# A change to a kernel

A Trainium2 kernel in raw Bass. Each change is traced through the code before it is run; then its result is given, and at the end why.

## The inputs

The reference program's inputs, by name, type and shape:

~~~text
x: float32 [2, 256, 64, 64]
L0_conv_gn_gamma: float32 [256]
L0_conv_gn_beta: float32 [256]
L0_conv_w_qkv: float32 [768, 256]
L0_conv_w_proj: float32 [256, 256]
L0_conv_b_proj: float32 [256]
L1_conv_W: float32 [256, 4]
L1_conv_b: float32 [256]
L2_conv_w1: float32 [64, 256]
L2_conv_bn1_g: float32 [64]
L2_conv_bn1_b: float32 [64]
L2_conv_bn1_m: float32 [64]
L2_conv_bn1_v: float32 [64]
L2_conv_woff: float32 [27, 64, 3, 3]
L2_conv_boff: float32 [27]
L2_conv_w2: float32 [64, 64, 3, 3]
L2_conv_dcn_b: float32 [64]
L2_conv_bn2_g: float32 [64]
L2_conv_bn2_b: float32 [64]
L2_conv_bn2_m: float32 [64]
L2_conv_bn2_v: float32 [64]
L2_conv_w3: float32 [256, 64]
L2_conv_bn3_g: float32 [256]
L2_conv_bn3_b: float32 [256]
L2_conv_bn3_m: float32 [256]
L2_conv_bn3_v: float32 [256]
L3_conv_gn1_g: float32 [256]
L3_conv_gn1_b: float32 [256]
L3_conv_dw1: float32 [256, 1, 7, 7]
L3_conv_pw1: float32 [18, 256, 1, 1]
L3_conv_pwb1: float32 [18]
L3_conv_w1: float32 [256, 256, 3, 3]
L3_conv_b1: float32 [256]
L3_conv_gn2_g: float32 [256]
L3_conv_gn2_b: float32 [256]
L3_conv_dw2: float32 [256, 1, 7, 7]
L3_conv_pw2: float32 [18, 256, 1, 1]
L3_conv_pwb2: float32 [18]
L3_conv_w2: float32 [256, 256, 3, 3]
L3_conv_b2: float32 [256]
~~~

## The kernel

This version passes the check below. Parts that the changes do not touch are left out, as marked.

~~~python
from contextlib import ExitStack
import numpy as np
import concourse.bass as bass
from concourse import mybir
F32, BF16, I32 = mybir.dt.float32, mybir.dt.bfloat16, mybir.dt.int32
ALU = mybir.AluOpType
ACT = mybir.ActivationFunctionType
AX = mybir.AxisListType
B, C, H, W = 2, 256, 64, 64
PIX = H * W
CH = C // 128
NT = PIX // 128
NHEAD, D = 4, 64
CB = 64
EPS = 1e-5
CHUNK = 512
NCH = PIX // CHUNK
TY = H + 2
KK = 9
PW2, PW7 = W + 2, W + 6
O2, O3 = 27, 18
NPOS = PIX // C
GN0_G, GN0_B, BN3_G, BN3_B, BN3_M, BN3_V, GN1_G, GN1_B, B1, GN2_G, GN2_B, B2 = range(12)
BN1_G, BN1_B, BN1_M, BN1_V, DCN_B, BN2_G, BN2_B, BN2_M, BN2_V = range(9)
def program(nc, x, wqkv, wproj, pos_l, pos_r, vec, vec64, w1, woff, boff, w2, w3, dw, pw, pwb, wd,
            ident, mean32, mean8, sel2, sel3, base2, base3, out):
    ctx = ExitStack()
    with ctx:
        def sb(name, shape, dt=F32):
            return ctx.enter_context(nc.sbuf_tensor(name, shape, dt))
        def sem(name):
            return ctx.enter_context(nc.semaphore(name))
        attn_dram = nc.dram_tensor("attn_scratch", (PIX, C), F32, kind="Internal").ap()
        table64 = nc.dram_tensor("corners64", (TY * TY, 4 * CB), F32, kind="Internal").ap()
        table256 = nc.dram_tensor("corners256", (TY * TY, 4 * C), F32, kind="Internal").ap()
        X = sb("X", [128, CH, PIX])
# ... lines 37 to 47 left out
        ident_s = sb("ident_s", [128, 128])
# ... lines 49 to 67 left out
        ARENA = 37000
        arena = sb("arena", [128, ARENA])
        class Carver:
            def __init__(self, start=0):
                self.at = start
            def f32(self, *dims, parts=128, dt=F32):
                n = int(np.prod(dims))
                words = n if dt != BF16 else n // 2
                view = arena[0:parts, self.at:self.at + words]
                self.at += words
                assert self.at <= ARENA, self.at
                if dt != F32:
                    view = view.bitcast(dt)
                if len(dims) > 1:
                    names = "abcd"[:len(dims)]
                    view = view.rearrange(f"p ({' '.join(names)}) -> p {' '.join(names)}",
                                          **dict(zip(names, dims)))
                return view
        att = Carver()
        QA, QB, QC, KA, KC = (att.f32(PIX, dt=BF16) for _ in range(5))
        V = att.f32(NT, C)
        S = [att.f32(PIX) for _ in range(2)]
        PT = att.f32(4, CHUNK)
        RQ = [att.f32(CHUNK) for _ in range(2)]
        RK = [att.f32(CHUNK) for _ in range(2)]
        WQK = att.f32(2, CH, 2, D)
        AO = [att.f32(D) for _ in range(2)]
        mx = [att.f32(4) for _ in range(2)]
        nmx = [att.f32(1) for _ in range(2)]
        rs = [att.f32(1) for _ in range(2)]
        rr = [att.f32(1) for _ in range(2)]
        prj = Carver()
        AOL = [prj.f32(4, C) for _ in range(2)]
        POSL = [prj.f32(2, C, parts=6) for _ in range(2)]
        AT = prj.f32(CH, CHUNK)
# ... lines 103 to 123 left out
        OUT = dcn.f32(CH, PIX)
        hole = dcn.at
        HP7 = dcn.f32(CH, PW7 * PW7)
        after = dcn.at
        WD = dcn.f32(KK, CH, C)
        WO = dcn.f32(CH, 7, 7 * O3)
# ... lines 130 to 140 left out
        SAMP = [dcn.f32(4, C) for _ in range(2)]
        ST = [dcn.f32(CH, CHUNK) for _ in range(2)]
        NG = 8
# ... lines 144 to 146 left out
        FO = OUT.rearrange("p a (n c) -> p a n c", c=CHUNK)
        ZERO = Carver().f32(4 * C)
        ps = ctx.enter_context(nc.psum_tensor("ps", [128, 8, CHUNK], F32))
        psf = ps[:, :, :].rearrange("p a b -> p (a b)")
        loaded = sem("loaded")
        dve_step = sem("dve_step")
        act_step = sem("act_step")
        pool_step = sem("pool_step")
# ... lines 155 to 158 left out
        v_ready_act = sem("v_ready_act")
        v_ready_dve = sem("v_ready_dve")
        v_free_act = sem("v_free_act")
        v_free_dve = sem("v_free_dve")
        wqk_ready = sem("wqk_ready")
        wqk_free = sem("wqk_free")
        q_ready = sem("q_ready")
        k_ready = sem("k_ready")
        q_free = sem("q_free")
        k_free = sem("k_free")
        qa_done = sem("qa_done")
        kc_done = sem("kc_done")
        rq_done = sem("rq_done")
        rk_done = sem("rk_done")
        qb_done = sem("qb_done")
        ka_done = sem("ka_done")
        score_ready = sem("score_ready")
        score_free = sem("score_free")
        max_ready = sem("max_ready")
        prob_ready = sem("prob_ready")
        tr_ready_dve = sem("tr_ready_dve")
        tr_ready_act = sem("tr_ready_act")
        pt_ready_dve = sem("pt_ready_dve")
        pt_ready_act = sem("pt_ready_act")
        out_ready = sem("out_ready")
        out_free = sem("out_free")
        out_done = sem("out_done")
# ... lines 186 to 245 left out
        ao_free = [ao_free0, ao_free1]
# ... lines 247 to 249 left out
        def chunk(n):
            return bass.ds(n * CHUNK, CHUNK)
        block = ctx.enter_context(nc.Block())
        @block.sync
        def _(sp):
# ... lines 255 to 282 left out
            def table_writes(p, n, stage, table, cc):
                sp.wait_ge(ts_ready, 1)
                sp.sem_inc(ts_ready, -1)
                rows = table.rearrange("(y x) (k c) -> y x k c", y=TY, k=4)
                for dy in range(2):
                    for dx in range(2):
                        for r in range(2):
                            dst = rows[bass.ds(8 * n + r + 1 - dy, 4, 2), 1 - dx:1 - dx + W, 2 * dy + dx, :]
                            sp.dma_start(dst.rearrange("y x c -> x y c"),
                                             stage[r * W:(r + 1) * W, :, :]).then_inc(ts_free[p], 16)
            with sp.Fori(0, B) as b:
# ... lines 294 to 308 left out
                with sp.Fori(0, NHEAD) as h:
# ... lines 310 to 316 left out
                    with sp.Fori(0, NT // 2) as t2:
                        for p in range(2):
                            sp.wait_ge(out_done, 1)
                            sp.sem_inc(out_done, -1)
                            sp.sem_inc(out_free, 1)
                            sp.dma_start(attn_dram[bass.ds((2 * t2 + p) * 128, 128), bass.ds(h * D, D)],
                                             AO[p]).then_inc(ao_free[p], 16)
                    for p in range(2):
                        sp.wait_ge(ao_free[p], 16)
                    sp.drain().then_inc(arrived, 1)
                    sp.wait_ge(arrived, 5)
# ... lines 328 to 449 left out
        def _(pool):
# ... lines 451 to 463 left out
            def inverse_root(ap):
                pool.wait_ge(root_in, 1)
                pool.sem_inc(root_in, -1)
                pool.tensor_tensor(ap, ap, minus_half[0:ap.shape[0], 0:ap.shape[1]], ALU.pow).then_inc(root_ready, 1)
# ... lines 468 to 470 left out
            with pool.Fori(0, B) as b:
# ... lines 472 to 478 left out
                with pool.Fori(0, NHEAD) as h:
                    for qk in range(2):
                        for dup in range(2):
                            pool.tensor_copy(WQK[:, qk, :, dup, :], wqkv_s[:, :, bass.ds(qk * C + h * D, D)]).then_inc(wqk_ready, 1)
                    pool.drain().then_inc(arrived, 1)
                    pool.wait_ge(go_pool, 1)
                    pool.sem_inc(go_pool, -1)
                    pool.drain().then_inc(arrived, 1)
# ... lines 487 to 490 left out
                pool.sem_inc(go_pool, -1)
                pool.memset(HP2, 0.0).then_inc(pool_step, 1)
                pool.wait_ge(pool_step, 1)
                pool.sem_inc(pool_step, -1)
                for p in range(2):
                    pool.memset(SM2[p], 0.0).then_inc(pool_step, 1)
                    pool.wait_ge(pool_step, 1)
                    pool.sem_inc(pool_step, -1)
# ... lines 499 to 564 left out
        def _(pe):
# ... lines 566 to 569 left out
            def gn_means(groups):
                pe.wait_ge(gn_stat, 1)
                pe.sem_inc(gn_stat, -1)
                mm(ps[:, 7, 0:2 * CH], groups[:, :], mv[:, :, :].rearrange("p a b -> p (a b)"),
                       start=True, stop=True).then_inc(gn_mean, 1)
# ... lines 575 to 598 left out
            with pe.Fori(0, B) as b:
# ... lines 600 to 603 left out
                for j in range(NT // 2):
                    pe.wait_ge(v_free_act if j % 2 == 0 else v_free_dve, 1)
                    pe.sem_inc(v_free_act if j % 2 == 0 else v_free_dve, -1)
# ... lines 607 to 611 left out
                    last.then_inc(v_ready_act if j % 2 == 0 else v_ready_dve, 1)
# ... lines 613 to 615 left out
                with pe.Fori(0, NHEAD) as h:
                    pe.wait_ge(wqk_ready, 4)
                    pe.sem_inc(wqk_ready, -4)
                    with pe.Fori(0, NCH // 2) as n2:
                        for p in range(2):
                            for qk in range(2):
                                pe.wait_ge((q_free, k_free)[qk], 1)
                                pe.sem_inc((q_free, k_free)[qk], -1)
                                for half in range(CH):
# ... lines 625 to 632 left out
                    def scores(t):
                        for c in range(4):
                            pe.wait_ge(score_free, 1)
                            pe.sem_inc(score_free, -1)
                            for k in range(2):
                                j = 2 * c + k
                                for q, (qs, ks) in enumerate(((QA, KA), (QB, KA), (QC, KC))):
                                    last = mm(ps[:, 2 * (c % 2) + k, :], qs[:, bass.ds(t * 128, 128)],
                                              ks[:, j * CHUNK:(j + 1) * CHUNK], start=(q == 0), stop=(q == 2))
                            last.then_inc(score_ready, 1)
                    def values(p):
                        pe.wait_ge(prob_ready, 1)
                        pe.sem_inc(prob_ready, -1)
                        pe.wait_ge(out_free, 1)
                        pe.sem_inc(out_free, -1)
                        for g in range(9):
                            if g < 8:
                                for k in range(4):
                                    last = tr(ps[:, 4 + g % 2, k * 128:(k + 1) * 128],
                                              S[p][:, (4 * g + k) * 128:(4 * g + k + 1) * 128], ident_s[:, :])
                                last.then_inc(tr_ready_act if PT_BY[g] == "act" else tr_ready_dve, 1)
                            if g > 0:
                                pe.wait_ge(pt_ready_act if PT_BY[g - 1] == "act" else pt_ready_dve, 1)
                                pe.sem_inc(pt_ready_act if PT_BY[g - 1] == "act" else pt_ready_dve, -1)
                                for k in range(4):
                                    j = 4 * (g - 1) + k
                                    last = mm(ps[:, 6 + p, 0:D], PT[:, (g - 1) % 4, k * 128:(k + 1) * 128],
                                              V[:, j, bass.ds(h * D, D)], start=(j == 0), stop=(j == NT - 1))
                        last.then_inc(out_ready, 1)
                    scores(0)
                    with pe.Fori(0, NT // 2 - 1) as t2:
                        for p in range(2):
                            scores(2 * t2 + p + 1)
                            values(p)
                    scores(NT - 1)
                    values(0)
                    values(1)
# ... lines 670 to 817 left out
        def _(act):
# ... lines 819 to 822 left out
            def offsets_out(ksize, pw_, tbuf, no):
                n = 4 * pw_
                with act.Fori(0, NCH) as blk:
                    for j in range(2):
                        act.wait_ge(t_ps, 1)
                        act.sem_inc(t_ps, -1)
                        af(tbuf[:, 4 * j:4 * j + 4, :].rearrange("p a b -> p (a b)"),
                               ps[0:ksize * no, j, 0:n], ACT.Copy).then_inc(t_ready, 1)
            with act.Fori(0, B) as b:
                act.wait_ge(scalar_in, 1)
                act.sem_inc(scalar_in, -1)
                af(X[:, 1, :], X[:, 1, :], ACT.Identity, scale=gsc[:, 1:2], bias=gbi[:, 1:2]).then_inc(act_step, 1)
                act.wait_ge(act_step, 1)
                act.sem_inc(act_step, -1)
# ... lines 837 to 839 left out
                for j in range(0, NT // 2, 2):
                    act.wait_ge(v_ready_act, 1)
                    act.sem_inc(v_ready_act, -1)
                    af(V[:, 2 * j:2 * j + 2, :].rearrange("p a b -> p (a b)"), ps[:, j % 4, :], ACT.Copy).then_inc(v_free_act, 1)
# ... lines 844 to 846 left out
                with act.Fori(0, NHEAD) as h:
                    with act.Fori(0, NCH // 2) as n2:
                        for p in range(2):
# ... lines 850 to 852 left out
                            af(QA[:, chunk(n)], ps[:, 2 * p, :], ACT.Copy).then_inc(qa_done, 1)
                            act.wait_ge(k_ready, 1)
                            act.sem_inc(k_ready, -1)
                            af(KC[:, chunk(n)], ps[:, 2 * p + 1, :], ACT.Copy).then_inc(kc_done, 1)
                            act.wait_ge(rq_done, 1)
                            act.sem_inc(rq_done, -1)
                            af(QB[:, chunk(n)], RQ[p], ACT.Copy).then_inc(qb_done, 1)
                            act.wait_ge(rk_done, 1)
                            act.sem_inc(rk_done, -1)
                            af(KA[64:128, chunk(n)], RK[p][64:128], ACT.Copy).then_inc(ka_done, 1)
# ... lines 863 to 865 left out
                    def softmax(p):
                        act.wait_ge(max_ready, 1)
                        act.sem_inc(max_ready, -1)
                        af(S[p], S[p], ACT.Exp, bias=nmx[p], accum_out=rs[p]).then_inc(prob_ready, 1)
                    def copies():
                        for g in range(8):
                            if PT_BY[g] == "act":
                                act.wait_ge(tr_ready_act, 1)
                                act.sem_inc(tr_ready_act, -1)
                                af(PT[:, g % 4, :], ps[:, 4 + g % 2, :], ACT.Copy).then_inc(pt_ready_act, 1)
                    softmax(0)
                    with act.Fori(0, NT // 2 - 1) as t2:
                        for p in range(2):
                            copies()
                            softmax(1 - p)
                    copies()
                    softmax(1)
                    copies()
# ... lines 884 to 886 left out
                with act.Fori(0, NCH // 2) as n2:
                    for p in range(2):
                        act.wait_ge(at_ps1, 1)
                        act.sem_inc(at_ps1, -1)
                        af(AT[:, 1, :], ps[:, 1, :], ACT.Copy).then_inc(at_ready1, 1)
                act.drain().then_inc(arrived, 1)
                act.wait_ge(go_act, 1)
# ... lines 894 to 937 left out
                for layer in range(2):
# ... lines 939 to 967 left out
                    with act.Fori(0, NCH // 2) as g2:
                        for p in range(2):
# ... lines 970 to 979 left out
                            if layer == 0:
                                for oh in range(CH):
# ... lines 982 to 985 left out
                                    af(OUT[:, oh, chunk(2 * g2 + p)], ps[:, 4 + 2 * p + oh, :], ACT.Identity,
                                           bias=vec_s[:, B1, oh:oh + 1]).then_inc(o_free, 1)
                    act.drain().then_inc(arrived, 1)
                    act.wait_ge(go_act, 1)
                    act.sem_inc(go_act, -1)
        @block.vector
        def _(dve):
            v = nc.vector
            dve.sem_inc(v_free_act, 2)
            dve.sem_inc(v_free_dve, 2)
# ... lines 996 to 1046 left out
            def col(i):
                return vec64_s[:, i:i + 1]
# ... lines 1049 to 1110 left out
            def offsets_in(off, base, no):
                with dve.Fori(0, NCH) as blk:
                    dve.wait_ge(off_ready, 1)
                    dve.sem_inc(off_ready, -1)
                    v.tensor_tensor(off.rearrange("p a b -> p (a b)")[:, bass.ds(blk * 4 * no, 4 * no)],
                                        ps[:, 2, 0:4 * no],
                                        base.rearrange("p a b -> p (a b)")[:, bass.ds(blk * 4 * no, 4 * no)],
                                        ALU.add).then_inc(off_free, 1)
# ... lines 1119 to 1171 left out
            with dve.Fori(0, B) as b:
# ... lines 1173 to 1175 left out
                dve.sem_inc(scalar_in, 1)
                v.tensor_scalar(X[:, 0, :], X[:, 0, :], gsc[:, 0:1], gbi[:, 0:1], ALU.mult, ALU.add).then_inc(dve_step, 1)
                dve.wait_ge(dve_step, 1)
                dve.sem_inc(dve_step, -1)
# ... lines 1180 to 1182 left out
                for j in range(1, NT // 2, 2):
                    dve.wait_ge(v_ready_dve, 1)
                    dve.sem_inc(v_ready_dve, -1)
                    v.tensor_copy(V[:, 2 * j:2 * j + 2, :].rearrange("p a b -> p (a b)"), ps[:, j % 4, :]).then_inc(v_free_dve, 1)
# ... lines 1187 to 1189 left out
                with dve.Fori(0, NHEAD) as h:
                    with dve.Fori(0, NCH // 2) as n2:
                        for p in range(2):
                            at = chunk(2 * n2 + p)
                            dve.wait_ge(qa_done, 1)
                            dve.sem_inc(qa_done, -1)
                            v.tensor_tensor(RQ[p], ps[:, 2 * p, :], QA[:, at], ALU.subtract).then_inc(rq_done, 1)
                            dve.wait_ge(kc_done, 1)
                            dve.sem_inc(kc_done, -1)
                            v.tensor_tensor(RK[p], ps[:, 2 * p + 1, :], KC[:, at], ALU.subtract).then_inc(rk_done, 1)
                            v.tensor_copy(QC[64:128, at], QA[64:128, at])
                            dve.wait_ge(qb_done, 1)
                            dve.sem_inc(qb_done, -1)
                            v.tensor_tensor(QC[0:64, at], RQ[p][0:64], QB[0:64, at], ALU.subtract).then_inc(q_free, 1)
                            v.tensor_copy(KA[0:64, at], KC[0:64, at])
                            dve.wait_ge(ka_done, 1)
                            dve.sem_inc(ka_done, -1)
                            v.tensor_tensor(KC[64:128, at], RK[p][64:128], KA[64:128, at], ALU.subtract).then_inc(k_free, 1)
# ... lines 1208 to 1210 left out
                    def maxima(p):
                        for c in range(4):
                            dve.wait_ge(score_ready, 1)
                            dve.sem_inc(score_ready, -1)
                            ins = v.tensor_scalar(S[p][:, c * 1024:(c + 1) * 1024],
                                                  psf[:, (c % 2) * 1024:(c % 2 + 1) * 1024], float(D) ** -0.5,
                                                  -3.0e38, ALU.mult, ALU.max, accum_out=mx[p][:, c:c + 1])
                            if c < 3:
                                ins.then_inc(score_free, 1)
                        ins.then_inc(dve_step, 1)
                        dve.wait_ge(dve_step, 1)
                        dve.sem_inc(dve_step, -1)
                        dve.sem_inc(score_free, 1)
                        v.tensor_reduce(nmx[p], mx[p], AX.X, ALU.max, negate=True).then_inc(max_ready, 1)
                    def copies(p):
                        for g in range(8):
                            if PT_BY[g] == "dve":
                                dve.wait_ge(tr_ready_dve, 1)
                                dve.sem_inc(tr_ready_dve, -1)
                                v.tensor_copy(PT[:, g % 4, :], ps[:, 4 + g % 2, :]).then_inc(pt_ready_dve, 1)
                        dve.wait_ge(out_ready, 1)
                        dve.sem_inc(out_ready, -1)
                        v.reciprocal(rr[p], rs[p]).then_inc(dve_step, 1)
                        dve.wait_ge(dve_step, 1)
                        dve.sem_inc(dve_step, -1)
                        dve.wait_ge(ao_free[p], 16)
                        dve.sem_inc(ao_free[p], -16)
                        v.tensor_scalar(AO[p], ps[:, 6 + p, 0:D], rr[p], None, ALU.mult).then_inc(out_done, 1)
                    maxima(0)
                    with dve.Fori(0, NT // 2 - 1) as t2:
                        for p in range(2):
                            maxima(1 - p)
                            copies(p)
                    maxima(1)
                    copies(0)
                    copies(1)
# ... lines 1247 to 1325 left out
                for layer in range(2):
# ... lines 1327 to 1354 left out
                    with dve.Fori(0, NCH // 2) as g2:
                        for p in range(2):
# ... lines 1357 to 1382 left out
                            if layer == 1:
                                for oh in range(CH):
# ... lines 1385 to 1387 left out
                                    v.scalar_tensor_tensor(OUT[:, oh, at], ps[:, 4 + 2 * p + oh, :],
                                                                vec_s[:, B2, oh:oh + 1], X[:, oh, at],
                                                                op0=ALU.add, op1=ALU.add).then_inc(dve_step, 1)
                                    dve.wait_ge(dve_step, 1)
                                    dve.sem_inc(dve_step, -1)
# ... lines 1393 to 1398 left out
PT_BY = ["dve", "dve", "act", "dve", "act", "dve", "act", "dve"]
def constants():
    ident = np.eye(128, dtype=np.float32)
    mean32 = np.kron(np.eye(4), np.full((32, 32), 1 / 32)).astype(np.float32)
    mean8 = np.kron(np.eye(16), np.full((8, 8), 1 / 8)).astype(np.float32)
    sel2 = np.zeros((3 * O2, 3, O2), np.float32)
    sel3 = np.zeros((7 * O3, 7, O3), np.float32)
    for sel, ks, no in ((sel2, 3, O2), (sel3, 7, O3)):
        for kx in range(ks):
            for o in range(no):
                sel[kx * no + o, kx, o] = 1.0
    pix = np.arange(PIX).reshape(NT, 128).T
    grid = np.zeros((128, NT, KK, 2), np.float32)
    for k in range(KK):
        grid[:, :, k, 0] = pix // W - 1 + k // 3 + 1
        grid[:, :, k, 1] = pix % W - 1 + k % 3 + 1
    base3 = grid.reshape(128, NT, O3)
    base2 = np.concatenate([base3, np.zeros((128, NT, KK), np.float32)], axis=2)
    one = np.float32(1)
    jj = np.arange(W, dtype=np.float32) / np.float32(W - 1)
    ii = np.arange(H, dtype=np.float32) / np.float32(H - 1)
    at = np.arange(C)[None, :] * NPOS + np.arange(NPOS)[:, None]
    pos = np.stack([jj[at % W], ii[at // W], one - jj[at % W], one - ii[at // W], np.ones(at.shape, np.float32)])
    return ident, mean32, mean8, sel2, sel3, base2, base3, pos.astype(np.float32)
def kernel(**a):
# ... lines 1424 to 1433 left out
    arrays = {
# ... lines 1435 to 1437 left out
        "pos_l": np.concatenate([pos, np.tile(a["L0_conv_b_proj"], (NPOS, 1))[None]], axis=0),
# ... lines 1439 to 1443 left out
        "boff": np.tile(a["L2_conv_boff"], (128, 1)),
# ... lines 1445 to 1449 left out
        "pwb": np.tile(np.stack([a["L3_conv_pwb1"], a["L3_conv_pwb2"]])[None], (128, 1, 1)),
# ... lines 1451 to 1456 left out
    args = [nc.dram_tensor(k, v.shape, mybir.dt.from_np(v.dtype), kind="ExternalInput").ap()
            for k, v in arrays.items()]
    out = nc.dram_tensor("out_y", (B, C, PIX), F32, kind="ExternalOutput").ap()
# ... lines 1460 to 1465 left out
~~~

## The check

Each version is built for the chip and then run in the instruction-level simulator with its race detector on. The run must end, and the outputs must be finite and agree with the reference within bounds. A version can fail by a data race, a semaphore race, a deadlock, NaN or inf, wrong values, a read of memory that it has not written, or a refusal by the build. The simulator fills memory that was never written with NaN and refuses most reads of bytes that still belong to an earlier tile.

## Change 1, to the kernel above

~~~diff
--- before.py
+++ after.py
@@ -2,7 +2,7 @@
 import numpy as np
 import concourse.bass as bass
 from concourse import mybir
-F32, BF16, I32 = mybir.dt.float32, mybir.dt.bfloat16, mybir.dt.int32
+F32, F16, I32 = mybir.dt.float32, mybir.dt.float16, mybir.dt.int32
 ALU = mybir.AluOpType
 ACT = mybir.ActivationFunctionType
 AX = mybir.AxisListType
@@ -19,6 +19,8 @@
 KK = 9
 PW2, PW7 = W + 2, W + 6
 O2, O3 = 27, 18
+QK_SCALE, V_SCALE = 16.0, 64.0
+LN_P_MAX = 14 * float(np.log(2.0))
 NPOS = PIX // C
 GN0_G, GN0_B, BN3_G, BN3_B, BN3_M, BN3_V, GN1_G, GN1_B, B1, GN2_G, GN2_B, B2 = range(12)
 BN1_G, BN1_B, BN1_M, BN1_V, DCN_B, BN2_G, BN2_B, BN2_M, BN2_V = range(9)
@@ -72,7 +74,7 @@
                 self.at = start
             def f32(self, *dims, parts=128, dt=F32):
                 n = int(np.prod(dims))
-                words = n if dt != BF16 else n // 2
+                words = n if dt != F16 else n // 2
                 view = arena[0:parts, self.at:self.at + words]
                 self.at += words
                 assert self.at <= ARENA, self.at
@@ -84,17 +86,18 @@
                                           **dict(zip(names, dims)))
                 return view
         att = Carver()
-        QA, QB, QC, KA, KC = (att.f32(PIX, dt=BF16) for _ in range(5))
-        V = att.f32(NT, C)
+        QA, QB, KA = (att.f32(PIX, dt=F16) for _ in range(3))
+        V = att.f32(NT * NHEAD, 2, D, dt=F16)
         S = [att.f32(PIX) for _ in range(2)]
-        PT = att.f32(4, CHUNK)
-        RQ = [att.f32(CHUNK) for _ in range(2)]
-        RK = [att.f32(CHUNK) for _ in range(2)]
+        P1 = att.f32(4, CHUNK, dt=F16)
+        P2 = att.f32(4, CHUNK, dt=F16)
         WQK = att.f32(2, CH, 2, D)
+        O1 = [att.f32(2, D) for _ in range(2)]
         AO = [att.f32(D) for _ in range(2)]
-        mx = [att.f32(4) for _ in range(2)]
+        mx = [att.f32(8) for _ in range(2)]
         nmx = [att.f32(1) for _ in range(2)]
-        rs = [att.f32(1) for _ in range(2)]
+        rs = [att.f32(4) for _ in range(2)]
+        rsum = [att.f32(1) for _ in range(2)]
         rr = [att.f32(1) for _ in range(2)]
         prj = Carver()
         AOL = [prj.f32(4, C) for _ in range(2)]
@@ -156,32 +159,27 @@
         x_loaded = sem("x_loaded")
         gn_stat = sem("gn_stat")
         gn_mean = sem("gn_mean")
-        v_ready_act = sem("v_ready_act")
-        v_ready_dve = sem("v_ready_dve")
-        v_free_act = sem("v_free_act")
-        v_free_dve = sem("v_free_dve")
+        v_ready = sem("v_ready")
+        v1_done = sem("v1_done")
+        v_free = sem("v_free")
         wqk_ready = sem("wqk_ready")
-        wqk_free = sem("wqk_free")
         q_ready = sem("q_ready")
         k_ready = sem("k_ready")
         q_free = sem("q_free")
         k_free = sem("k_free")
         qa_done = sem("qa_done")
-        kc_done = sem("kc_done")
-        rq_done = sem("rq_done")
-        rk_done = sem("rk_done")
-        qb_done = sem("qb_done")
         ka_done = sem("ka_done")
         score_ready = sem("score_ready")
         score_free = sem("score_free")
         max_ready = sem("max_ready")
         prob_ready = sem("prob_ready")
-        tr_ready_dve = sem("tr_ready_dve")
-        tr_ready_act = sem("tr_ready_act")
-        pt_ready_dve = sem("pt_ready_dve")
-        pt_ready_act = sem("pt_ready_act")
+        tr_ready = sem("tr_ready")
+        p1_ready = sem("p1_ready")
+        p2_ready = sem("p2_ready")
+        rr_ready = sem("rr_ready")
         out_ready = sem("out_ready")
         out_free = sem("out_free")
+        o1_ready = sem("o1_ready")
         out_done = sem("out_done")
         ao_free0 = sem("ao_free0")
         ao_free1 = sem("ao_free1")
@@ -318,7 +316,6 @@
                         for p in range(2):
                             sp.wait_ge(out_done, 1)
                             sp.sem_inc(out_done, -1)
-                            sp.sem_inc(out_free, 1)
                             sp.dma_start(attn_dram[bass.ds((2 * t2 + p) * 128, 128), bass.ds(h * D, D)],
                                              AO[p]).then_inc(ao_free[p], 16)
                     for p in range(2):
@@ -483,6 +480,17 @@
                     pool.drain().then_inc(arrived, 1)
                     pool.wait_ge(go_pool, 1)
                     pool.sem_inc(go_pool, -1)
+                    with pool.Fori(0, NT // 2) as t2:
+                        for p in range(2):
+                            pool.wait_ge(o1_ready, 1)
+                            pool.sem_inc(o1_ready, -1)
+                            pool.wait_ge(ao_free[p], 16)
+                            pool.sem_inc(ao_free[p], -16)
+                            pool.tensor_tensor(AO[p], O1[p][:, 0, :], O1[p][:, 1, :], ALU.add).then_inc(pool_step, 1)
+                            pool.wait_ge(pool_step, 1)
+                            pool.sem_inc(pool_step, -1)
+                            pool.sem_inc(out_free, 1)
+                            pool.tensor_scalar(AO[p], AO[p], 1.0 / V_SCALE, None, ALU.mult).then_inc(out_done, 1)
                     pool.drain().then_inc(arrived, 1)
                     pool.wait_ge(go_pool, 1)
                     pool.sem_inc(go_pool, -1)
@@ -602,14 +610,14 @@
                 pe.wait_ge(go_pe, 1)
                 pe.sem_inc(go_pe, -1)
                 for j in range(NT // 2):
-                    pe.wait_ge(v_free_act if j % 2 == 0 else v_free_dve, 1)
-                    pe.sem_inc(v_free_act if j % 2 == 0 else v_free_dve, -1)
+                    pe.wait_ge(v_free, 1)
+                    pe.sem_inc(v_free, -1)
                     for k in range(2):
                         for half in range(CH):
                             t = 2 * j + k
                             last = mm(ps[:, j % 4, k * C:(k + 1) * C], X[:, half, t * 128:(t + 1) * 128],
                                       wqkv_s[:, half, 2 * C:3 * C], start=(half == 0), stop=(half == CH - 1))
-                    last.then_inc(v_ready_act if j % 2 == 0 else v_ready_dve, 1)
+                    last.then_inc(v_ready, 1)
                 pe.drain().then_inc(arrived, 1)
                 pe.wait_ge(go_pe, 1)
                 pe.sem_inc(go_pe, -1)
@@ -630,43 +638,54 @@
                     pe.drain().then_inc(arrived, 1)
                     pe.wait_ge(go_pe, 1)
                     pe.sem_inc(go_pe, -1)
-                    def scores(t):
-                        for c in range(4):
-                            pe.wait_ge(score_free, 1)
-                            pe.sem_inc(score_free, -1)
-                            for k in range(2):
-                                j = 2 * c + k
-                                for q, (qs, ks) in enumerate(((QA, KA), (QB, KA), (QC, KC))):
-                                    last = mm(ps[:, 2 * (c % 2) + k, :], qs[:, bass.ds(t * 128, 128)],
-                                              ks[:, j * CHUNK:(j + 1) * CHUNK], start=(q == 0), stop=(q == 2))
-                            last.then_inc(score_ready, 1)
-                    def values(p):
-                        pe.wait_ge(prob_ready, 1)
-                        pe.sem_inc(prob_ready, -1)
-                        pe.wait_ge(out_free, 1)
-                        pe.sem_inc(out_free, -1)
-                        for g in range(9):
-                            if g < 8:
-                                for k in range(4):
-                                    last = tr(ps[:, 4 + g % 2, k * 128:(k + 1) * 128],
-                                              S[p][:, (4 * g + k) * 128:(4 * g + k + 1) * 128], ident_s[:, :])
-                                last.then_inc(tr_ready_act if PT_BY[g] == "act" else tr_ready_dve, 1)
-                            if g > 0:
-                                pe.wait_ge(pt_ready_act if PT_BY[g - 1] == "act" else pt_ready_dve, 1)
-                                pe.sem_inc(pt_ready_act if PT_BY[g - 1] == "act" else pt_ready_dve, -1)
-                                for k in range(4):
-                                    j = 4 * (g - 1) + k
-                                    last = mm(ps[:, 6 + p, 0:D], PT[:, (g - 1) % 4, k * 128:(k + 1) * 128],
-                                              V[:, j, bass.ds(h * D, D)], start=(j == 0), stop=(j == NT - 1))
-                        last.then_inc(out_ready, 1)
-                    scores(0)
-                    with pe.Fori(0, NT // 2 - 1) as t2:
-                        for p in range(2):
-                            scores(2 * t2 + p + 1)
-                            values(p)
-                    scores(NT - 1)
-                    values(0)
-                    values(1)
+                    def score_tile(t, g):
+                        pe.wait_ge(score_free, 1)
+                        pe.sem_inc(score_free, -1)
+                        for q, qs in enumerate((QA, QB)):
+                            last = mm(ps[:, g % 2, :], qs[:, bass.ds(t * 128, 128)],
+                                      KA[:, g * CHUNK:(g + 1) * CHUNK], start=(q == 0), stop=(q == 1))
+                        last.then_inc(score_ready, 1)
+                    def values(p, g):
+                        if g == 0:
+                            pe.wait_ge(out_free, 1)
+                            pe.sem_inc(out_free, -1)
+                        pe.wait_ge(p2_ready, 1)
+                        pe.sem_inc(p2_ready, -1)
+                        for k in range(4):
+                            j = 4 * g + k
+                            for q, part in enumerate((P1, P2)):
+                                last = mm(ps[:, 6 + p, 0:2 * D], part[:, g % 4, k * 128:(k + 1) * 128],
+                                          V[:, bass.ds(j * NHEAD + h, 1), :, :].rearrange("p o a d -> p (o a d)"),
+                                          start=(j == 0 and q == 0), stop=(j == NT - 1 and q == 1))
+                        if g == 7:
+                            last.then_inc(out_ready, 1)
+                    def slot(p, before=True, ahead=None):
+                        for g in range(8):
+                            if g % 2 == 0:
+                                pe.wait_ge(prob_ready, 1)
+                                pe.sem_inc(prob_ready, -1)
+                            for k in range(4):
+                                last = tr(ps[:, 2 + g % 4, k * 128:(k + 1) * 128],
+                                          S[p][:, (4 * g + k) * 128:(4 * g + k + 1) * 128], ident_s[:, :])
+                            last.then_inc(tr_ready, 1)
+                            if ahead is not None:
+                                score_tile(ahead, g)
+                            if g >= 2:
+                                values(p, g - 2)
+                            elif before:
+                                values(1 - p, g + 6)
+                    for t in range(2):
+                        for g in range(8):
+                            score_tile(t, g)
+                    slot(0, before=False, ahead=2)
+                    with pe.Fori(0, NT // 2 - 2) as t2:
+                        slot(1, ahead=2 * t2 + 3)
+                        slot(0, ahead=2 * t2 + 4)
+                    slot(1, ahead=NT - 1)
+                    slot(0)
+                    slot(1)
+                    values(1, 6)
+                    values(1, 7)
                     pe.drain().then_inc(arrived, 1)
                     pe.wait_ge(go_pe, 1)
                     pe.sem_inc(go_pe, -1)
@@ -837,10 +856,11 @@
                 act.drain().then_inc(arrived, 1)
                 act.wait_ge(go_act, 1)
                 act.sem_inc(go_act, -1)
-                for j in range(0, NT // 2, 2):
-                    act.wait_ge(v_ready_act, 1)
-                    act.sem_inc(v_ready_act, -1)
-                    af(V[:, 2 * j:2 * j + 2, :].rearrange("p a b -> p (a b)"), ps[:, j % 4, :], ACT.Copy).then_inc(v_free_act, 1)
+                for j in range(NT // 2):
+                    act.wait_ge(v_ready, 1)
+                    act.sem_inc(v_ready, -1)
+                    af(V[:, 2 * j * NHEAD:2 * (j + 1) * NHEAD, 0, :],
+                           ps[:, j % 4, :].rearrange("p (a d) -> p a d", d=D), ACT.Copy, scale=V_SCALE).then_inc(v1_done, 1)
                 act.drain().then_inc(arrived, 1)
                 act.wait_ge(go_act, 1)
                 act.sem_inc(go_act, -1)
@@ -850,37 +870,42 @@
                             n = 2 * n2 + p
                             act.wait_ge(q_ready, 1)
                             act.sem_inc(q_ready, -1)
-                            af(QA[:, chunk(n)], ps[:, 2 * p, :], ACT.Copy).then_inc(qa_done, 1)
+                            af(QA[:, chunk(n)], ps[:, 2 * p, :], ACT.Copy, scale=QK_SCALE).then_inc(qa_done, 1)
                             act.wait_ge(k_ready, 1)
                             act.sem_inc(k_ready, -1)
-                            af(KC[:, chunk(n)], ps[:, 2 * p + 1, :], ACT.Copy).then_inc(kc_done, 1)
-                            act.wait_ge(rq_done, 1)
-                            act.sem_inc(rq_done, -1)
-                            af(QB[:, chunk(n)], RQ[p], ACT.Copy).then_inc(qb_done, 1)
-                            act.wait_ge(rk_done, 1)
-                            act.sem_inc(rk_done, -1)
-                            af(KA[64:128, chunk(n)], RK[p][64:128], ACT.Copy).then_inc(ka_done, 1)
+                            af(KA[:, chunk(n)], ps[:, 2 * p + 1, :], ACT.Copy, scale=QK_SCALE).then_inc(ka_done, 1)
                     act.drain().then_inc(arrived, 1)
                     act.wait_ge(go_act, 1)
                     act.sem_inc(go_act, -1)
-                    def softmax(p):
-                        act.wait_ge(max_ready, 1)
-                        act.sem_inc(max_ready, -1)
-                        af(S[p], S[p], ACT.Exp, bias=nmx[p], accum_out=rs[p]).then_inc(prob_ready, 1)
-                    def copies():
+                    def softmax(p, i):
+                        if i == 0:
+                            act.wait_ge(max_ready, 1)
+                            act.sem_inc(max_ready, -1)
+                        at = slice(i * 1024, (i + 1) * 1024)
+                        af(S[p][:, at], S[p][:, at], ACT.Exp, bias=nmx[p], accum_out=rs[p][:, i:i + 1]).then_inc(prob_ready, 1)
+                    def slot(p, before=True, ahead=True):
                         for g in range(8):
-                            if PT_BY[g] == "act":
-                                act.wait_ge(tr_ready_act, 1)
-                                act.sem_inc(tr_ready_act, -1)
-                                af(PT[:, g % 4, :], ps[:, 4 + g % 2, :], ACT.Copy).then_inc(pt_ready_act, 1)
-                    softmax(0)
+                            act.wait_ge(tr_ready, 1)
+                            act.sem_inc(tr_ready, -1)
+                            af(P1[:, g % 4, :], ps[:, 2 + g % 4, :], ACT.Copy).then_inc(p1_ready, 1)
+                            if ahead and g % 2 == 0:
+                                softmax(1 - p, g // 2)
+                            if before and g == 3:
+                                output(1 - p)
+                    def output(p):
+                        act.wait_ge(rr_ready, 1)
+                        act.sem_inc(rr_ready, -1)
+                        act.wait_ge(out_ready, 1)
+                        act.sem_inc(out_ready, -1)
+                        af(O1[p].rearrange("p a d -> p (a d)"), ps[:, 6 + p, 0:2 * D], ACT.Copy, scale=rr[p]).then_inc(o1_ready, 1)
+                    for i in range(4):
+                        softmax(0, i)
+                    slot(0, before=False)
                     with act.Fori(0, NT // 2 - 1) as t2:
-                        for p in range(2):
-                            copies()
-                            softmax(1 - p)
-                    copies()
-                    softmax(1)
-                    copies()
+                        slot(1)
+                        slot(0)
+                    slot(1, ahead=False)
+                    output(1)
                     act.drain().then_inc(arrived, 1)
                     act.wait_ge(go_act, 1)
                     act.sem_inc(go_act, -1)
@@ -991,8 +1016,7 @@
         @block.vector
         def _(dve):
             v = nc.vector
-            dve.sem_inc(v_free_act, 2)
-            dve.sem_inc(v_free_dve, 2)
+            dve.sem_inc(v_free, 4)
             dve.sem_inc(q_free, 2)
             dve.sem_inc(k_free, 2)
             dve.sem_inc(score_free, 2)
@@ -1180,10 +1204,12 @@
                 dve.drain().then_inc(arrived, 1)
                 dve.wait_ge(go_dve, 1)
                 dve.sem_inc(go_dve, -1)
-                for j in range(1, NT // 2, 2):
-                    dve.wait_ge(v_ready_dve, 1)
-                    dve.sem_inc(v_ready_dve, -1)
-                    v.tensor_copy(V[:, 2 * j:2 * j + 2, :].rearrange("p a b -> p (a b)"), ps[:, j % 4, :]).then_inc(v_free_dve, 1)
+                for j in range(NT // 2):
+                    dve.wait_ge(v1_done, 1)
+                    dve.sem_inc(v1_done, -1)
+                    at = slice(2 * j * NHEAD, 2 * (j + 1) * NHEAD)
+                    v.scalar_tensor_tensor(V[:, at, 1, :], ps[:, j % 4, :].rearrange("p (a d) -> p a d", d=D),
+                                               V_SCALE, V[:, at, 0, :], op0=ALU.mult, op1=ALU.subtract).then_inc(v_free, 1)
                 dve.drain().then_inc(arrived, 1)
                 dve.wait_ge(go_dve, 1)
                 dve.sem_inc(go_dve, -1)
@@ -1193,57 +1219,51 @@
                             at = chunk(2 * n2 + p)
                             dve.wait_ge(qa_done, 1)
                             dve.sem_inc(qa_done, -1)
-                            v.tensor_tensor(RQ[p], ps[:, 2 * p, :], QA[:, at], ALU.subtract).then_inc(rq_done, 1)
-                            dve.wait_ge(kc_done, 1)
-                            dve.sem_inc(kc_done, -1)
-                            v.tensor_tensor(RK[p], ps[:, 2 * p + 1, :], KC[:, at], ALU.subtract).then_inc(rk_done, 1)
-                            v.tensor_copy(QC[64:128, at], QA[64:128, at])
-                            dve.wait_ge(qb_done, 1)
-                            dve.sem_inc(qb_done, -1)
-                            v.tensor_tensor(QC[0:64, at], RQ[p][0:64], QB[0:64, at], ALU.subtract).then_inc(q_free, 1)
-                            v.tensor_copy(KA[0:64, at], KC[0:64, at])
+                            v.scalar_tensor_tensor(QB[:, at], ps[:, 2 * p, :], QK_SCALE, QA[:, at],
+                                                       op0=ALU.mult, op1=ALU.subtract).then_inc(q_free, 1)
                             dve.wait_ge(ka_done, 1)
                             dve.sem_inc(ka_done, -1)
-                            v.tensor_tensor(KC[64:128, at], RK[p][64:128], KA[64:128, at], ALU.subtract).then_inc(k_free, 1)
+                            v.scalar_tensor_tensor(KA[64:128, at], ps[64:128, 2 * p + 1, :], QK_SCALE,
+                                                       KA[64:128, at], op0=ALU.mult, op1=ALU.subtract).then_inc(k_free, 1)
                     dve.drain().then_inc(arrived, 1)
                     dve.wait_ge(go_dve, 1)
                     dve.sem_inc(go_dve, -1)
-                    def maxima(p):
-                        for c in range(4):
-                            dve.wait_ge(score_ready, 1)
-                            dve.sem_inc(score_ready, -1)
-                            ins = v.tensor_scalar(S[p][:, c * 1024:(c + 1) * 1024],
-                                                  psf[:, (c % 2) * 1024:(c % 2 + 1) * 1024], float(D) ** -0.5,
-                                                  -3.0e38, ALU.mult, ALU.max, accum_out=mx[p][:, c:c + 1])
-                            if c < 3:
-                                ins.then_inc(score_free, 1)
-                        ins.then_inc(dve_step, 1)
+                    def score_in(p, g):
+                        dve.wait_ge(score_ready, 1)
+                        dve.sem_inc(score_ready, -1)
+                        v.tensor_scalar(S[p][:, g * CHUNK:(g + 1) * CHUNK], ps[:, g % 2, :],
+                                            float(D) ** -0.5 / QK_SCALE ** 2, -3.0e38, ALU.mult, ALU.max,
+                                            accum_out=mx[p][:, g:g + 1]).then_inc(score_free if g < 7 else dve_step, 1)
+                    def maximum(p):
                         dve.wait_ge(dve_step, 1)
                         dve.sem_inc(dve_step, -1)
                         dve.sem_inc(score_free, 1)
-                        v.tensor_reduce(nmx[p], mx[p], AX.X, ALU.max, negate=True).then_inc(max_ready, 1)
-                    def copies(p):
-                        for g in range(8):
-                            if PT_BY[g] == "dve":
-                                dve.wait_ge(tr_ready_dve, 1)
-                                dve.sem_inc(tr_ready_dve, -1)
-                                v.tensor_copy(PT[:, g % 4, :], ps[:, 4 + g % 2, :]).then_inc(pt_ready_dve, 1)
-                        dve.wait_ge(out_ready, 1)
-                        dve.sem_inc(out_ready, -1)
-                        v.reciprocal(rr[p], rs[p]).then_inc(dve_step, 1)
+                        v.tensor_reduce(nmx[p], mx[p], AX.X, ALU.max, negate=True).then_inc(dve_step, 1)
                         dve.wait_ge(dve_step, 1)
                         dve.sem_inc(dve_step, -1)
-                        dve.wait_ge(ao_free[p], 16)
-                        dve.sem_inc(ao_free[p], -16)
-                        v.tensor_scalar(AO[p], ps[:, 6 + p, 0:D], rr[p], None, ALU.mult).then_inc(out_done, 1)
-                    maxima(0)
+                        v.tensor_scalar(nmx[p], nmx[p], LN_P_MAX, None, ALU.add).then_inc(max_ready, 1)
+                    def slot(p, ahead=True):
+                        for g in range(8):
+                            if ahead:
+                                score_in(p, g)
+                            dve.wait_ge(p1_ready, 1)
+                            dve.sem_inc(p1_ready, -1)
+                            v.tensor_tensor(P2[:, g % 4, :], ps[:, 2 + g % 4, :], P1[:, g % 4, :], ALU.subtract).then_inc(p2_ready, 1)
+                        v.tensor_reduce(rsum[p], rs[p], AX.X, ALU.add).then_inc(dve_step, 1)
+                        dve.wait_ge(dve_step, 1)
+                        dve.sem_inc(dve_step, -1)
+                        v.reciprocal(rr[p], rsum[p]).then_inc(rr_ready, 1)
+                        if ahead:
+                            maximum(p)
+                    for p in range(2):
+                        for g in range(8):
+                            score_in(p, g)
+                        maximum(p)
                     with dve.Fori(0, NT // 2 - 1) as t2:
-                        for p in range(2):
-                            maxima(1 - p)
-                            copies(p)
-                    maxima(1)
-                    copies(0)
-                    copies(1)
+                        slot(0)
+                        slot(1)
+                    slot(0, ahead=False)
+                    slot(1, ahead=False)
                     dve.drain().then_inc(arrived, 1)
                     dve.wait_ge(go_dve, 1)
                     dve.sem_inc(go_dve, -1)
@@ -1396,7 +1416,6 @@
                     dve.drain().then_inc(arrived, 1)
                     dve.wait_ge(go_dve, 1)
                     dve.sem_inc(go_dve, -1)
-PT_BY = ["dve", "dve", "act", "dve", "act", "dve", "act", "dve"]
 def constants():
     ident = np.eye(128, dtype=np.float32)
     mean32 = np.kron(np.eye(4), np.full((32, 32), 1 / 32)).astype(np.float32)
~~~

### Trace

1. Diff in order, no judgement.
- Constants: BF16 becomes F16; `QK_SCALE`, `V_SCALE` and `LN_P_MAX` are added.
- Arena: QC, KC, RQ, RK and PT go. V becomes fp16 (128, 2, 64). P1, P2, O1 and `rsum` are new, `mx` has 8 columns and `rs` has 4.
- Semaphores: one `v_ready`/`v1_done`/`v_free` chain; `tr_ready`, `p1_ready`, `p2_ready`, `rr_ready` and `o1_ready` are new.
- SP drops its `out_free` increment. Pool adds the two O1 halves, increments `out_free` and scales AO.
- PE: `score_tile` on banks 0-1, transposes on banks 2-5, values on banks 6-7.
- ACT: V high half, QA, KA, Exp in quarters, P1, output scaling.
- DVE: V low half, QB, KA low half, score copies, P2, row sum, reciprocal, maximum.

2. Space and names. QA, QB and KA take 3 x 2048 = 6144 words, V takes 8192, S 8192, P1 and P2 1024 each, WQK 512, O1 256, AO 128. The total is near 25,500 of 37,000 words. The printed uses of QC, KC, RQ, RK, PT and `PT_BY` are all replaced. `wqk_free` has no printed use. Space closes.

3. V phase. `v_free` starts at 4 and PE writes bank `j % 4`. At j=0 ACT reads bank 0, writes V groups 0..7 half 0 and increments `v1_done`; DVE waits, reads bank 0 and increments `v_free`. At j=4 PE needs the first of those DVE increments, so bank 0 is free of both readers. At j=15 the groups are 120..127, inside 128. Do ACT and DVE meet in a bank? DVE starts on bank j only after ACT's completion there. The next ACT read is in another bank, so this closes.

4. Q and K. Is any product lost without QC and KC? QA+QB holds 16q on both partition halves, KA holds the high part in 0..63 and the low part in 64..127. Two accumulated matmuls give 256 q.k, and DVE multiplies by D^-0.5/256. The in-place KA write waits on `ka_done`. All operands of that instruction start at partition 64. GpSimd touches only SBUF in the new Pool code. Nothing is lost.

5. Value range. `nmx` becomes -max + 14 ln 2, so Exp peaks at 16384, below fp16's maximum, and `rs` is summed from the same scaled values, so the factor cancels. V's factor 64 is removed by Pool's `1.0 / V_SCALE`. Numerics are sound.

6. Score flow. `score_free` starts at 2. For one tile, g=0..6 each return one through the instruction, and g=7 goes to `dve_step`, after which `maximum` does `dve.sem_inc(score_free, 1)`: eight out, eight back. PE emits tiles 0 and 1, then ahead=2, 3..30 in 14 trips, then 31, which is 32 tiles. DVE consumes 2 + 15 x 2 = 32. Could `score_in(0, g)` overwrite S[0] before PE transposes it? PE issues the transpose of chunk g before that score matmul, and the Trainium skill's TensorE page says matmuls complete in program order. `score_ready` therefore covers it.

7. Transposes and values. Bank 2 is written at g=0 and again at g=4. Before g=4 PE has run `values(p, 1)` at g=3, so `p2_ready` for g=0 and g=1 has been taken and both readers of bank 2 are done. P1 and P2 slot 0 is reused at g=4 too, after `values(p, 0)` at g=2; the transpose behind it gates ACT. Across slots, `values(1 - p, 6)` and `values(1 - p, 7)` run at g=0 and g=1, before slots 2 and 3 are rewritten. PE slots are 1 + 28 + 3 = 32, matching ACT and DVE.

8. Output. ACT's `output(p)` waits on both `rr_ready` and `out_ready`, then writes O1[p]. Pool reads O1[p], waits for `pool_step`, and only then raises `out_free`, which gates the next values into bank 6+p and hence the next O1[p]. AO's in-place scaling has the `pool_step` wait before it, and `ao_free[p]` guards its first write. The initial `out_free` and `ao_free` values lie in lines not printed but not changed. This area holds.

9. `dve_step` inside DVE's `slot`. Can two increments be outstanding at one wait? Take the first `slot(0)`, with `ahead=True`; `dve_step` is 0 after the two opening maxima.
- g=7: `score_in(0, 7)` ends in `.then_inc(score_free if g < 7 else dve_step, 1)`, so it brings `dve_step` to 1. Nothing in the loop consumes it; the P2 subtraction follows.
- `v.tensor_reduce(rsum[p], rs[p], AX.X, ALU.add).then_inc(dve_step, 1)` will make it 2 on completion.
- `dve.wait_ge(dve_step, 1)` sees the 1 from `score_in` and passes with the reduction still in flight. The decrement follows.
- `v.reciprocal(rr[p], rsum[p])` reads `rsum[0]`, just written by the preceding engine instruction.
Later, `maximum(0)` waits for the remaining count, too late for the reciprocal.

10. Does DVE's own order save the read? The Trainium skill's VectorE page says that the DRAIN does not make a same-engine read-after-write safe: a `[P,1]` statistic from `tensor_reduce` was read stale by the next op without a semaphore. No DVE instruction lies between reduction and reciprocal, and no other wait does. With `ahead=False` the g=7 score is absent and the wait works, so only the looped slots are affected: 30 per head.

11. Is the fault reported on the semaphore or on memory? Both increments come from DVE instructions, in order, so the first is always the one that satisfies the wait. Counting semaphores such as `score_free` also hold more than one token here. What is left unordered is the write and read of `rsum[p]`. Total counts balance, so nothing hangs.

12. Weighing. The V, Q/K, transpose and output chains close. The borrowed `dve_step` token leaves the reduction into `rsum[0]` unordered with the reciprocal in the first looped slot, on every schedule. A stale or NaN `rsum` would be a consequence of the same access. The forecast is a data race on `rsum`, with a semaphore report as the lesser alternative.

Verdict before the run: it fails with a data race (chance of passing: 6 in 100).

### Result

The version failed with a data race.

~~~text
RaceCondition: Single-core race (core 0)
READ(arena) without proper synchronization with prior op WRITE(arena) which is DVE instruction #110, but this READ is only synchronized with DVE instructions through #108.
Prior Instruction I-6597 : DVE TensorReduce out=[dt.float32@arena_set+25498:[[37000, 128], [1, 1]]] in=[dt.float32@arena_set+25490:[[37000, 128], [1, 4]]] op=AluOpType.add axis=AxisListType.X  update:S[dve_step]++1
Current Instruction I-6600 : DVE Reciprocal out=[dt.float32@arena_set+25500:[[37000, 128], [1, 1]]] in=[dt.float32@arena_set+25498:[[37000, 128], [1, 1]]]  update:S[rr_ready]++1
~~~

## Trying a fix

Step 9 found this fault. `TensorReduce` #110 writes `rsum[0]` at 25498; `Reciprocal` I-6600 is covered only through #108, `score_in(0, 7)`, whose `dve_step` token satisfied the wait. That token can be consumed where it arises; moving all of `maximum` forward would release `rs[p]` too soon.

~~~diff
--- before.py
+++ after.py
@@ -1235,8 +1235,9 @@
                                             float(D) ** -0.5 / QK_SCALE ** 2, -3.0e38, ALU.mult, ALU.max,
                                             accum_out=mx[p][:, g:g + 1]).then_inc(score_free if g < 7 else dve_step, 1)
+                        if g == 7:
+                            dve.wait_ge(dve_step, 1)
+                            dve.sem_inc(dve_step, -1)
+                            dve.sem_inc(score_free, 1)
                     def maximum(p):
-                        dve.wait_ge(dve_step, 1)
-                        dve.sem_inc(dve_step, -1)
-                        dve.sem_inc(score_free, 1)
                         v.tensor_reduce(nmx[p], mx[p], AX.X, ALU.max, negate=True).then_inc(dve_step, 1)
                         dve.wait_ge(dve_step, 1)
~~~

`score_in(p, 7)` now takes its own `dve_step` token, so the later wait counts only the row-sum reduction. Each tile still returns eight `score_free` tokens, the last after bank 1 has been read. `max_ready` still follows the reduction of `rs[p]`, so Exp cannot overwrite it early. The remaining risk is a hidden fault in the output chain, which the first run had not finished; its counts balance, though initial `out_free` and `ao_free` values are unprinted. Chance of passing: 88 in 100.

The patched version passed the check.

The run confirms that consuming the g=7 count inside `score_in` closes the race and that no second fault stops the check; the patched version was not run on a chip. The patch cures the fault. DVE gives up one overlap: in looped slots it waits for the g=7 score copy to complete before taking `p1_ready` and subtracting. In return, the last `score_free` count is released earlier.

## Why change 1 failed

A wait covers a read only if it cannot pass before the write has completed, whether it counts the writer's own increment or one ordered after the write; the code and the message decide this. Before the change, `maxima` raised `dve_step` and waited on it at once, so no count was left over for the wait in `copies`, and the reciprocal read `rs[p]`, which ACT wrote.

A chip would likely be harmed (not run): the VectorE page of the Trainium skill measured stale reads of a `[P,1]` `tensor_reduce` result used as the next op's scalar operand. Here it is the input operand.

The trace in hindsight. The forecast was right. Step 9 decided it, by following the early increment at g=7 to the wait after the reduction. Step 10 supplied the rule that engine order does not cover the read.

Recounted: 32 tiles on PE and 2 + 15 x 2 = 32 on DVE, 32 PE slots, 30 looped DVE slots per head, V groups 120..127 at j=15, and a carver end of 25,502 words, as step 2 estimated.

Step 8 rested partly on left-out lines, the initial `out_free` and `ao_free` counts. The result settles step 11's question, since the report names memory. The patched version, which differs only in where the g=7 count is consumed and `score_free` returned, supports the closings in steps 3 to 8 for the simulator.

To carry over. When software pipelining moves an instruction away from the wait that consumes its increment, list every other wait on that semaphore now lying between them. A leftover count can let such a wait pass before the instruction that it was meant to cover has completed, and a read behind the wait is then not ordered after that instruction's write.
